# A change to a kernel

A Trainium2 kernel in Tile. Each change is traced through the code before it is run; then its result is given, and at the end why.

## The inputs

From the reference program:

~~~python
kernel_name = 'mk_perceiver_d4_seqx_r4_52ba4f'
~~~

The reference program's inputs, by name, type and shape:

~~~text
x: float32 [16, 64, 256]
ctx_1024: float32 [16, 1601, 256]
mask_BxSxS2_bk1: bool [16, 64, 1601]
mask_1xSxS2_ff0: float32 [1, 64, 1601]
L0_attn_wq: float32 [256, 64]
L0_attn_bq: float32 [64]
L0_attn_wqc: float32 [64, 128]
L0_attn_bqc: float32 [128]
L0_attn_wqr: float32 [256, 128]
L0_attn_bqr: float32 [128]
L0_attn_wkv: float32 [256, 64]
L0_attn_bkv: float32 [64]
L0_attn_wkr: float32 [256, 128]
L0_attn_bkr: float32 [128]
L0_attn_wkc: float32 [64, 128]
L0_attn_bkc: float32 [128]
L0_attn_wv: float32 [64, 256]
L0_attn_bv: float32 [256]
L0_attn_wo: float32 [256, 256]
L0_attn_bo: float32 [256]
L0_ffn_Wg: float32 [8, 256]
L0_ffn_W1: float32 [8, 682, 256]
L0_ffn_W2: float32 [8, 682, 256]
L0_ffn_W3: float32 [8, 256, 682]
L1_xattn_Wq: float32 [256, 512]
L1_xattn_Wk: float32 [256, 512]
L1_xattn_Wv: float32 [256, 512]
L1_xattn_Wo: float32 [512, 256]
L1_xattn_bo: float32 [256]
L1_attn_w_qkv: float32 [768, 256]
L1_attn_b_qkv: float32 [768]
L1_attn_w_out: float32 [256, 256]
L1_attn_b_out: float32 [256]
L1_ffn_w1: float32 [1024, 256]
L1_ffn_conv_w: float32 [1024, 1, 3]
L1_ffn_conv_b: float32 [1024]
L1_ffn_w2: float32 [256, 1024]
L2_xattn_kernel_q: float32 [1, 1, 256, 256]
L2_xattn_kernel_k: float32 [1, 1, 256, 256]
L2_xattn_kernel_v: float32 [1, 1, 256, 256]
L2_xattn_bias_q: float32 [256]
L2_xattn_bias_k: float32 [256]
L2_xattn_bias_v: float32 [256]
L2_attn_Wq: float32 [256, 256]
L2_attn_Wk: float32 [256, 256]
L2_attn_Wv: float32 [256, 256]
L2_attn_Wfc: float32 [256, 256]
L2_attn_bfc: float32 [256]
L2_attn_gamma: float32 [256]
L2_attn_beta: float32 [256]
L2_ffn_wg_red: float32 [16, 256]
L2_ffn_wg: float32 [8, 16]
L2_ffn_w1: float32 [8, 256, 1024]
L2_ffn_b1: float32 [8, 1024]
L2_ffn_w2: float32 [8, 1024, 256]
L2_ffn_b2: float32 [8, 256]
L3_attn_cpe1_w: float32 [256, 1, 3]
L3_attn_cpe1_b: float32 [256]
L3_attn_norm1_g: float32 [256]
L3_attn_norm1_b: float32 [256]
L3_attn_in_w: float32 [256, 256]
L3_attn_in_b: float32 [256]
L3_attn_actp_w: float32 [256, 256]
L3_attn_actp_b: float32 [256]
L3_attn_dwc_w: float32 [256, 1, 3]
L3_attn_dwc_b: float32 [256]
L3_attn_qk_w: float32 [256, 512]
L3_attn_qk_b: float32 [512]
L3_attn_lepe_w: float32 [256, 1, 3]
L3_attn_lepe_b: float32 [256]
L3_attn_out_w: float32 [256, 256]
L3_attn_out_b: float32 [256]
L3_attn_cpe2_w: float32 [256, 1, 3]
L3_attn_cpe2_b: float32 [256]
L3_attn_norm2_g: float32 [256]
L3_attn_norm2_b: float32 [256]
L3_attn_fc1_w: float32 [256, 1024]
L3_attn_fc1_b: float32 [1024]
L3_attn_fc2_w: float32 [1024, 256]
L3_attn_fc2_b: float32 [256]
L3_ffn_router_w: float32 [8, 256]
L3_ffn_w1: float32 [8, 256, 1024]
L3_ffn_w2: float32 [8, 1024, 256]
~~~

## The kernel

This version passes the check below. Parts that the changes do not touch are left out, as marked.

~~~python
import math
import numpy as np
import concourse.bass as bass
import concourse.tile as tile
from concourse import mybir
F32 = mybir.dt.float32
U8 = mybir.dt.uint8
U32 = mybir.dt.uint32
AF = mybir.ActivationFunctionType
ALU = mybir.AluOpType
AX = mybir.AxisListType
PSUM = bass.MemoryType.PSUM
P = 128
B, S, D = 16, 64, 256
# ... lines 15 to 23 left out
E = 8
CAP = max(1, int(1.25 * NTOK / E * 2))
# ... lines 26 to 33 left out
def _constants():
    p = np.arange(P)
    cols, at = [], {}
    def put(name, a):
        a = np.asarray(a, np.float64).reshape(P, -1)
        n = sum(c.shape[1] for c in cols)
        at[name] = (n, a.shape[1])
        cols.append(a)
    same = (p[:, None] // S) == (p[None, :] // S)
# ... lines 43 to 86 left out
def _layout(inp):
# ... lines 88 to 119 left out
    def rows(*mats):
# ... lines 121 to 126 left out
    out["L0_experts"] = rows(
# ... lines 128 to 130 left out
    out["L2_experts"] = rows(a["L2_ffn_w1"], a["L2_ffn_w2"], a["L2_ffn_b1"].reshape(E, 8 * P, 1))
    out["L3_experts"] = rows(a["L3_ffn_w1"], a["L3_ffn_w2"])
    pv = []
    for name, n in _PVEC:
# ... lines 135 to 142 left out
        pv.append(v)
# ... lines 144 to 147 left out
class Net:
# ... lines 149 to 209 left out
    def slot(self, pool, tag, parts):
# ... lines 211 to 213 left out
        for src in parts:
            k, n = src.shape
            full, rest = divmod(k, P)
            nch = full + (rest > 0)
# ... lines 218 to 222 left out
            if rest:
                self.nc.sync.dma_start(v[:rest, full, :], src[full * P :, :])
            views.append(v)
# ... lines 226 to 234 left out
    def layernorm(self, small, src, out, eps=1e-5):
# ... lines 236 to 263 left out
    def ready_all(self):
# ... lines 265 to 267 left out
        for h in range(2):
# ... lines 269 to 278 left out
            parts.append((mv, rs))
# ... lines 280 to 337 left out
    def project_T(self, ps, w, xT, cols, tok):
        n = w.shape[1]
        for kc in range(n):
            self.mm(ps, w[:, kc, cols], xT[:, kc, tok], kc == 0, kc == n - 1)
    def project_N(self, ps, xT, t, w, cols=slice(None)):
        n = w.shape[1]
        for kc in range(n):
            self.mm(ps, xT[:, kc, t * P : (t + 1) * P], w[:, kc, cols], kc == 0, kc == n - 1)
# ... lines 346 to 360 left out
    def L0_xattn(self, _):
        nc, tc = self.nc, self.tc
        with (
            tc.tile_pool(name="l0x", bufs=1) as wk,
            tc.tile_pool(name="l0xm", bufs=4) as small,
        ):
# ... lines 367 to 373 left out
            ):
# ... lines 375 to 379 left out
                def fetch(b):
                    m8 = sp.tile([P, S2], U8, tag="m8", name="m8", bufs=1)
                    nc.sync.dma_start(m8[0:S], self.io["mask0"][b])
                    nc.sync.dma_start(m8[S:P], self.io["mask0"][b])
                    cn, cT = self.load_ctx(b, "ctx_ones")
                    for kc in range(2):
                        state[2 * b + kc] = dict(b=b, kc=kc, cn=cn, cT=cT, m8=m8, S=[])
# ... lines 387 to 399 left out
                def scores(u, c):
# ... lines 401 to 413 left out
                    st["S"].append(Sx)
# ... lines 415 to 439 left out
                def turn(u, c):
                    st = state[u]
                    Sx = st["S"][c]
                    if c == 3:
                        kn = _key_rows(12)
                        ps = self.psum(pst, [P, 4, P], "pst")
                        for j in range(4):
                            self.tr(ps[:kn, j, :], Sx[:, j, 3 * P : 3 * P + kn])
                        st["tail"] = sp.tile([P, 4, P], F32, tag="PTt", name="PTt")
                        self.pinned(nc.scalar.activation(st["tail"][:kn], ps[:kn], AF.Exp))
                    st["PT"] = []
                    for j in range(4):
                        ps = self.psum(pst, [P, 3, P], "pst")
                        for i in range(3):
                            self.tr(ps[:, i, :], Sx[:, j, i * P : (i + 1) * P])
                        PT = sp.tile([P, 3, P], F32, tag="PT", name="PT", bufs=8)
                        self.pinned(nc.scalar.activation(PT, ps, AF.Exp))
                        st["PT"].append(PT)
# ... lines 458 to 501 left out
                fetch(0)
                prepare(0)
                for n in range(N + 9):
                    if n % 8 == 0 and n // 8 + 1 < B:
                        fetch(n // 8 + 1)
# ... lines 507 to 512 left out
                    if 0 <= n - 5 < N:
                        turn(*divmod(n - 5, 4))
# ... lines 515 to 525 left out
    def L1_xattn(self, w):
# ... lines 527 to 530 left out
        with (
            tc.tile_pool(name="l1x", bufs=1) as wk,
            tc.tile_pool(name="l1xm", bufs=4) as small,
        ):
# ... lines 535 to 552 left out
            ):
                self.fixed = True
                qk, cT, cn, top, low, acc, Z, ZT = {}, {}, {}, {}, {}, {}, {}, {}
                tiles, oT = {}, {}
# ... lines 557 to 571 left out
                def scores(b, kt):
# ... lines 573 to 579 left out
                    st = tiles[b, kt] = ring.tile([P, 512], F32, tag="st", name="st")
# ... lines 581 to 586 left out
                def turn(b):
                    ps = self.psum(pst, [P, 4, P], "pst")
                    for g in range(4):
                        self.tr(ps[:, g, :], top[b][:, g * P : (g + 1) * P])
                    nm = small.tile([P, 4], F32, tag="nm", name="nm")
                    pin(nc.vector.tensor_reduce(nm, ps, AX.X, ALU.max, negate=True))
                    top[b] = sp.tile([P, 4, P], F32, tag="diag", name="diag", bufs=1)
                    pin(nc.vector.tensor_tensor(
                        top[b], self.ident.unsqueeze(1).to_broadcast([P, 4, P]),
                        nm.unsqueeze(2).to_broadcast([P, 4, P]), ALU.mult,
                    ))
# ... lines 598 to 602 left out
                def lower(b, kt):
                    kn = _key_rows(kt)
                    st = tiles[b, kt][:kn]
                    pin(nc.vector.tensor_tensor(st, st, low[b][:kn], ALU.add))
                    pin(nc.scalar.activation(st, st, AF.Exp, scale=HD**-0.5))
                def values(b, kt):
                    kn = _key_rows(kt)
                    st = tiles.pop((b, kt))
# ... lines 611 to 658 left out
                def at(t, fn, *args):
                    extra.setdefault(t, []).append((fn, args))
                at(3, self.add_bias, 2)
                for b in range(B):
                    t = NKT * b
                    at(t + NKT, turn, b)
# ... lines 665 to 672 left out
                def fetch(b):
                    (cT[b],) = self.slot(self.stream, "ctxT", (self.io["ctxT"][b],))
# ... lines 675 to 682 left out
                fetch(0)
                for j in range(4):
                    keys(0, j)
                for t in range(NKT * B + LAG + 3):
                    b, kt = divmod(t, NKT)
                    if b + 1 < B and kt == 0:
                        fetch(b + 1)
# ... lines 690 to 704 left out
    def L2_xattn(self, w):
# ... lines 706 to 708 left out
        with (
            tc.tile_pool(name="l2x", bufs=1) as wk,
            tc.tile_pool(name="l2xm", bufs=4) as small,
        ):
# ... lines 713 to 730 left out
            ):
# ... lines 732 to 793 left out
                for b in range(B):
# ... lines 795 to 799 left out
                    two.append((logits(b, kT), v))
# ... lines 801 to 804 left out
    def L3_xattn(self, _):
        nc, tc = self.nc, self.tc
        with (
            tc.tile_pool(name="l3x", bufs=1) as wk,
# ... lines 809 to 902 left out
        py = self.psum(pst, [P, D], "pst")
# ... lines 904 to 918 left out
    def two_values(self, V, t, pp, xT, w, bias):
        n, k = w.shape[1], xT.shape[0]
        bias = bias.rearrange("p (a i f) -> p a i f", i=2, f=16)
        ps = self.psum(pp, [P, 2, 8, 2, 16], "pst")
        for u in range(2):
            for kc in range(n):
                self.mm(
                    ps[:, u].rearrange("p a i f -> p (a i f)"),
                    xT[:, kc, (t + u) * P : (t + u + 1) * P], w[:k, kc, :],
# ... lines 928 to 937 left out
    def L0_attn(self, w):
        nc, tc = self.nc, self.tc
        wq, wkv, wqc, wkc, wqr, wkr, wv, wo = w
        with (
            tc.tile_pool(name="l0a", bufs=1) as wk,
            tc.tile_pool(name="l0am", bufs=4) as small,
            tc.tile_pool(name="l0a_s", bufs=1, space=PSUM) as pss,
        ):
# ... lines 946 to 1021 left out
            ):
# ... lines 1023 to 1048 left out
                def turn(t):
                    Sx = state[t]
                    PT = sp.tile([P, 8, P], F32, tag="PT", name="PT")
                    for g in range(2):
                        ps = self.psum(pst, [P, 4, P], "pst")
                        for i in range(4):
                            self.tr(ps[:, i, :], Sx[:, 4 * g + i, :])
                        self.pinned(nc.scalar.copy(PT[:, 4 * g : 4 * g + 4, :], ps))
                    state[t] = PT
# ... lines 1058 to 1067 left out
                for n in range(NT + 5):
# ... lines 1069 to 1076 left out
                    if 0 <= n - 2 < NT:
                        turn(n - 2)
# ... lines 1079 to 1113 left out
    def L1_attn(self, w):
# ... lines 1115 to 1117 left out
        with (
            tc.tile_pool(name="l1a", bufs=1) as wk,
# ... lines 1120 to 1204 left out
    def L2_attn(self, w):
        nc, tc, pin = self.nc, self.tc, self.pinned
        Wq, Wk, Wv, Wfc = w
        with (
            tc.tile_pool(name="l2a", bufs=1) as wk,
# ... lines 1210 to 1214 left out
        ):
# ... lines 1216 to 1282 left out
            def turn(t):
                ps = self.psum(pst, [P, P], "pst")
                self.tr(ps, Sx[t])
                Sx[t] = sp.tile([P, P], F32, tag="PT", name="PT")
                pin(nc.scalar.copy(Sx[t], ps))
# ... lines 1288 to 1292 left out
            for n in range(NT + 5):
                for lag, fn in (
                    (0, scores), (5, last), (4, back), (3, normal), (2, attend), (1, turn),
                    (0, values),
                ):
                    if 0 <= n - lag < NT:
                        fn(n - lag)
            self.fixed = False
    def first_max(self, small, lg, m, oh):
        nc = self.nc
        shape = [P, NT, E]
        nc.vector.tensor_reduce(m, lg, AX.X, ALU.max)
        nc.vector.tensor_tensor(oh, lg, m.to_broadcast(shape), ALU.is_equal)
        nc.vector.scalar_tensor_tensor(
            oh, oh, -float(E), self.c("iota8").unsqueeze(1).to_broadcast(shape), ALU.mult, ALU.add
        )
        lo = small.tile([P, NT, 1], F32, tag="first", name="first", bufs=2)
        nc.vector.tensor_reduce(lo, oh, AX.X, ALU.min)
        nc.vector.tensor_tensor(oh, oh, lo.to_broadcast(shape), ALU.is_equal)
    def top2(self, small, lg):
        nc = self.nc
        oh = small.tile([P, 2 * NT, E], F32, tag="oh", name="oh")
        gate = small.tile([P, 2 * NT], F32, tag="gate", name="gate")
        m = small.tile([P, 2, NT, 1], F32, tag="m", name="m")
        self.first_max(small, lg, m[:, 0], oh[:, :NT, :])
        lg2 = small.tile([P, NT, E], F32, tag="lg2", name="lg2")
        nc.vector.scalar_tensor_tensor(lg2, oh[:, :NT, :], -BIG, lg, ALU.mult, ALU.add)
        self.first_max(small, lg2, m[:, 1], oh[:, NT:, :])
        e2 = small.tile([P, NT], F32, tag="e2", name="e2")
        nc.vector.tensor_tensor(e2, m[:, 1, :, 0], m[:, 0, :, 0], ALU.subtract)
        nc.scalar.activation(e2, e2, AF.Exp)
        g1, g2 = gate[:, :NT], gate[:, NT:]
        nc.vector.tensor_scalar(g1, e2, 1.0, None, ALU.add)
        nc.vector.reciprocal(g1, g1)
        nc.vector.tensor_tensor(g2, e2, g1, ALU.mult)
        return oh, gate
    def places(self, small, pp, oh, K):
        nc = self.nc
        G, pad = K * NT, 8
        flat = oh.rearrange("p g e -> p (g e)")
        ps = self.psum(pp, [P, G, E], "pst")
        self.mm(ps.rearrange("p g e -> p (g e)"), self.c("ones"), flat)
        within = self.psum(pp, [P, G, E], "pst")
        self.mm(within.rearrange("p g e -> p (g e)"), self.c("tri"), flat)
        cum = [small.tile([P, pad + G, E], F32, tag=f"cum{i}", name="cum") for i in range(2)]
        for c in cum:
            nc.vector.memset(c[:, :pad, :], 0.0)
        nc.vector.tensor_copy(cum[0][:, pad:, :], ps)
        step = 1
        while step < G:
            nc.vector.tensor_tensor(
                cum[1][:, pad:, :], cum[0][:, pad:, :], cum[0][:, pad - step : pad - step + G, :],
                ALU.add,
            )
            cum.reverse()
            step *= 2
        place = small.tile([P, G, E], F32, tag="place", name="place")
        nc.vector.tensor_tensor(place, within, cum[0][:, pad - 1 : pad - 1 + G, :], ALU.add)
        return place, cum[0][:, pad + NT - 1, :], cum[0][:, pad + G - 1, :]
    def slots(self, small, pp, oh, gate, place, count, K, tiles):
        nc = self.nc
        G = K * NT
        full = small.tile([P, E, 8], F32, tag="full", name="full")
        nc.vector.tensor_tensor(
            full, count.unsqueeze(2).to_broadcast([P, E, 8]),
            self.c("steps").unsqueeze(1).to_broadcast([P, E, 8]), ALU.is_gt,
        )
        num = small.tile([P, E], F32, tag="num", name="num")
        nc.vector.tensor_reduce(num, full, AX.X, ALU.add)
        before = full
        nc.vector.tensor_tensor(
            before, num.unsqueeze(1).to_broadcast([P, E, E]),
            self.c("below").rearrange("p (a b) -> p a b", b=E), ALU.mult,
        )
        base = small.tile([P, E], F32, tag="base", name="base")
        nc.vector.tensor_reduce(base, before, AX.X, ALU.add)
        end = small.tile([P, E], F32, tag="end", name="end")
        nc.vector.tensor_tensor(end, base, num, ALU.add)
        past = small.tile([P, tiles, E], F32, tag="past", name="past")
        nc.vector.tensor_tensor(
            past, self.c("iota24")[:, :tiles].unsqueeze(2).to_broadcast([P, tiles, E]),
            end.unsqueeze(1).to_broadcast([P, tiles, E]), ALU.is_ge,
        )
        who = small.tile([P, tiles], F32, tag="who", name="who")
# ... lines 1377 to 1382 stand in the diff
        lo = small.tile([P, G], F32, tag="slot", name="slot")
        nc.vector.tensor_reduce(lo, place, AX.X, ALU.add)
        hi = small.tile([P, G], F32, tag="hi", name="hi")
        nc.vector.tensor_scalar(hi, lo, 1.0 / P, -63.5 / P, ALU.mult, ALU.add)
        nc.vector.tensor_scalar(hi, hi, MAGIC, MAGIC, ALU.add, ALU.subtract)
        nc.vector.scalar_tensor_tensor(lo, hi, -float(P), lo, ALU.mult, ALU.add)
        V = small.tile([P, 3, G, tiles], F32, tag="V", name="V")
        shape = [P, G, tiles]
        nc.vector.tensor_tensor(
            V[:, 2], self.c("iota24")[:, :tiles].unsqueeze(1).to_broadcast(shape),
            hi.unsqueeze(2).to_broadcast(shape), ALU.is_equal,
        )
        nc.gpsimd.tensor_tensor(V[:, 1], V[:, 2], gate.unsqueeze(2).to_broadcast(shape), ALU.mult)
        for k in range(K):
            g = slice(k * NT, (k + 1) * NT)
            nc.vector.tensor_tensor(
                V[:, 0, g], V[:, 2, g], self.c("tok").unsqueeze(2).to_broadcast([P, NT, tiles]),
                ALU.mult,
            )
        ps = self.psum(pp, [P, 3, tiles], "pst")
        for g in range(0, G, 4):
            R = small.tile([P, 4, P], F32, tag="R", name="R", bufs=2)
            nc.vector.tensor_tensor(
                R, self.c("iota128").unsqueeze(1).to_broadcast([P, 4, P]),
                lo[:, g : g + 4].unsqueeze(2).to_broadcast([P, 4, P]), ALU.is_equal,
            )
            for i in range(4):
                self.mm(ps, R[:, i, :], V[:, :, g + i, :], g + i == 0, g + i == G - 1)
        spare = self.c("spare")
        none = small.tile([P, tiles], F32, tag="none", name="none")
        nc.vector.tensor_scalar(none, ps[:, 2, :], -1.0, 1.0, ALU.mult, ALU.add)
        nc.vector.tensor_scalar(none, none, spare, None, ALU.mult)
        token = small.tile([P, tiles], U32, tag="token", name="token")
# ... lines 1416 to 1425 stand in the diff
        def fetch(i, rows):
            W = wp.tile([P, width], F32, tag="W", name="W", bufs=3)
            r = nc.values_load(
                rows[0:1, i : i + 1], [mybir.EngineType.SP], min_val=0, max_val=(E - 1) * P
            )
            for o in (slice(0, cols), slice(cols, width)):
                nc.sync.dma_start(W[:, o], self.io[weights][bass.ds(r, P), o])
            return W
        def gather(i):
            xs = sp.tile([P, D], F32, tag="xs", name="xs", bufs=3)
            nc.gpsimd.indirect_dma_start(
                xs, None, xin, bass.IndirectOffsetOnAxis(token[:, i : i + 1], 0),
                bounds_check=NTOK + SPARE - 1,
            )
            return xs
        def turn(xs):
            ps = self.psum(pst, [P, 2, P], "pst")
            for kc in range(2):
                self.tr(ps[:, kc, :], xs[:, kc * P : (kc + 1) * P])
            xT = sp.tile([P, 2, P], F32, tag="xT", name="xT")
            self.evac(xT, ps)
            return xT
        self.fixed = True
        W, xs = {0: fetch(0, rows)}, [gather(0), gather(1)]
# ... lines 1450 to 1463 stand in the diff
            for c in range(n):
                self.mm(po, hT[:, c, :], W2[:, c, :], c == 0, c == n - 1)
            y = sp.tile([P, D], F32, tag="y", name="y")
            nc.vector.tensor_scalar(y, po, share[:, i : i + 1], None, ALU.mult)
            nc.gpsimd.indirect_dma_start(
# ... lines 1469 to 1474 stand in the diff
                self.x[:, t : t + 2, :],
                total[t * P : (t + 2) * P, :].rearrange("(t p) d -> p t d", p=P),
            )
        if name != "l3":
            self.ready_all()
    def gate_logits(self, name, small, pst):
        nc, pin = self.nc, self.pinned
        xin = self.dram.tile([NTOK + SPARE, D], F32, tag=f"{name}i", name=f"{name}i")
        nc.sync.dma_start(
            xin[NTOK:, :].rearrange("p (a d) -> p a d", d=64),
            self.zero.unsqueeze(1).to_broadcast([P, D // 64, 64]),
        )
        lg = small.tile([P, NT, E], F32, tag="lg", name="lg")
        self.fixed = True
        if name == "l2":
            sq = small.tile([E, 16], F32, tag="sq", name="sq")
            nc.vector.tensor_tensor(sq, self.wg2, self.wg2, ALU.mult)
            nr = small.tile([E, 1], F32, tag="nr", name="nr")
            nc.vector.tensor_reduce(nr, sq, AX.X, ALU.add)
            nc.gpsimd.tensor_tensor(nr, nr, self.c("pow")[:E, 1:2], ALU.pow)
            nc.vector.tensor_scalar(nr, nr, 1e-4, None, ALU.max)
            nc.vector.reciprocal(nr, nr)
            wu = small.tile([E, 16], F32, tag="wu", name="wu")
            nc.vector.tensor_scalar(wu, self.wg2, nr, None, ALU.mult)
            ps = self.psum(pst, [P, E], "pst")
            self.tr(ps[:16, :], wu)
            wuT = small.tile([16, E], F32, tag="wuT", name="wuT")
            nc.vector.tensor_copy(wuT, ps[:16, :])
        turned = {}
        def turn(t):
            nc.sync.dma_start(xin[t * P : (t + 1) * P, :], self.xn[:, t, :])
            ps = self.psum(pst, [P, 2, P], "pst")
            for kc in range(2):
                self.tr(ps[:, kc, :], self.xn[:, t, kc * P : (kc + 1) * P])
            turned[t] = small.tile([P, 2, P], F32, tag="gx", name="gx", bufs=2)
            pin(nc.scalar.copy(turned[t], ps))
        def logits(t):
            xT = turned.pop(t)
            ps = self.psum(pst, [P, P], "pst")
            if name == "l2":
                w = self.gates[:, :, 2 * E : 2 * E + 16]
                for kc in range(2):
                    self.mm(ps[:16, :], w[:, kc, :], xT[:, kc, :], kc == 0, kc == 1)
                xr = small.tile([16, P], F32, tag="xr", name="xr", bufs=2)
                pin(nc.vector.tensor_copy(xr, ps[:16, :]))
                turned[t] = xr
                return
            o = 0 if name == "l0" else E
            for kc in range(2):
                self.mm(ps[:, :E], xT[:, kc, :], self.gates[:, kc, o : o + E], kc == 0, kc == 1)
            pin(nc.vector.tensor_copy(lg[:, t, :], ps[:, :E]))
        def reduced(t):
            if name == "l2":
                ps = self.psum(pst, [P, P], "pst")
                self.mm(ps[:, :E], turned.pop(t), wuT)
                pin(nc.vector.tensor_copy(lg[:, t, :], ps[:, :E]))
        for t in range(NT + 2):
            if t < NT:
                turn(t)
            if 0 <= t - 1 < NT:
                logits(t - 1)
            if 0 <= t - 2 < NT:
                reduced(t - 2)
            if t == 3:
                self.normalise()
        self.fixed = False
        return xin, lg
    def two_choices(self, small, pst, oh, gate, cap=None):
        nc = self.nc
        place, one, count = self.places(small, pst, oh, 2)
        if cap is not None:
            own = small.tile([P, 2 * NT, E], F32, tag="own", name="own")
            nc.vector.tensor_copy(own[:, :NT, :], place[:, :NT, :])
            nc.vector.tensor_tensor(
                own[:, NT:, :], place[:, NT:, :], one.unsqueeze(1).to_broadcast([P, NT, E]),
                ALU.subtract,
            )
            nc.vector.scalar_tensor_tensor(own, own, float(cap), oh, ALU.is_le, ALU.mult)
            kept = small.tile([P, 2 * NT], F32, tag="kept", name="kept")
            nc.vector.tensor_reduce(kept, own, AX.X, ALU.add)
            nc.vector.tensor_tensor(gate, gate, kept, ALU.mult)
        return self.slots(small, pst, oh, gate, place, count, 2, 23)
    def L0_ffn(self, _):
        nc, tc = self.nc, self.tc
        with (
            tc.tile_pool(name="l0f", bufs=1) as wk,
# ... lines 1561 to 1566 left out
        ):
            xin, lg = self.gate_logits("l0", small, pst)
            slots = self.two_choices(small, pst, *self.top2(small, lg))
            def hidden(W, xT):
                W1 = W[:, : 2 * HIDP].rearrange("p (c n) -> p c n", n=HIDP)
                W2 = W[:, 2 * HIDP : 4 * HIDP].rearrange("p (c n) -> p c n", n=HIDP)
                hT = sp.tile([P, NC0, P], F32, tag="hT", name="hT")
                for g in range(0, NC0, 3):
                    p1 = self.psum(psh, [P, 3, P], "p1")
                    p2 = self.psum(psh, [P, 3, P], "p2")
                    for w, ps in ((W1, p1), (W2, p2)):
                        for c in range(3):
                            cols = slice((g + c) * P, (g + c + 1) * P)
                            self.project_T(ps[:, c, :], w, xT, cols, slice(None))
                    s = sp.tile([P, 3, P], F32, tag="s", name="s", bufs=1)
                    nc.scalar.activation(s, p1, AF.Silu)
                    nc.vector.tensor_tensor(hT[:, g : g + 3, :], p2, s, ALU.mult)
                return hT
            self.experts(
                "l0", xin, slots, "L0_experts", 4 * HIDP + NC0 * D, 4 * HIDP, 23, wk, sp, pst, pso, hidden
            )
    def L2_ffn(self, _):
        nc, tc = self.nc, self.tc
        shape = [P, NT, E]
        with (
            tc.tile_pool(name="l2f", bufs=1) as wk,
# ... lines 1593 to 1598 left out
        ):
# ... lines 1600 to 1608 left out
            place, _one, count = self.places(small, pst, oh, 1)
            slots = self.slots(small, pst, oh, score[:, :, 0], place, count, 1, 15)
# ... lines 1611 to 1622 left out
            self.experts(
                "l2", xin, slots, "L2_experts", 4104, 2048, 15, wk, sp, pst, pso,
                self.gelu_hidden(sp, psh, 4096),
            )
    def gelu_hidden(self, sp, psh, bias=None):
        nc = self.nc
        def hidden(W, xT):
            W1 = W[:, :2048].rearrange("p (c n) -> p c n", n=1024)
            hT = sp.tile([P, 8, P], F32, tag="hT", name="hT")
            for g in range(0, 8, 4):
                ps = self.psum(psh, [P, 4, P], "psh")
                for c in range(4):
                    cols = slice((g + c) * P, (g + c + 1) * P)
                    self.project_T(ps[:, c, :], W1, xT, cols, slice(None))
                if bias is None:
                    nc.scalar.activation(hT[:, g : g + 4, :], ps, AF.Gelu)
                else:
                    for c in range(4):
                        b = W[:, bias + g + c : bias + g + c + 1]
                        nc.scalar.activation(hT[:, g + c, :], ps[:, c, :], AF.Gelu, bias=b)
            return hT
        return hidden
    def L3_ffn(self, _):
        nc, tc = self.nc, self.tc
        with (
            tc.tile_pool(name="l3f", bufs=1) as wk,
# ... lines 1649 to 1654 left out
        ):
            xin, lg = self.gate_logits("l3", small, pst)
            slots = self.two_choices(small, pst, *self.top2(small, lg), cap=CAP)
            self.experts(
                "l3", xin, slots, "L3_experts", 4096, 2048, 23, wk, sp, pst, pso,
# ... lines 1660 to 1694 left out
    def quant_x(self, k):
        nc = self.nc
        self.quant_next = k + 1
        if k < NT:
            self.xscale[k] = self.token_scale(self.xn[:, k, :], "xs")
# ... lines 1700 to 1704 left out
        if 0 <= k - 2 < NT:
            xt = self.xn[:, k - 2, :]
            self.pinned(nc.vector.tensor_scalar(
                xt, xt, MAGIC, self.xscale.pop(k - 2)[:, 0:1], ALU.subtract, ALU.mult
# ... lines 1709 to 1715 left out
    def L1_ffn(self, _):
        nc, tc = self.nc, self.tc
        w1, w2 = self.w1, self.w2
        NH, NU, U = 8, 4, 256
        pin = self.pinned
        cw, cb = self.pv("L1_ffn_conv_w"), self.pv("L1_ffn_conv_b")
        with (
            tc.tile_pool(name="l1f", bufs=2) as wk,
            tc.tile_pool(name="l1fs", bufs=2) as sp,
            tc.tile_pool(name="l1f_p", bufs=3, space=PSUM) as pp,
            tc.tile_pool(name="l1f_n", bufs=1, space=PSUM) as pn,
        ):
# ... lines 1728 to 1731 left out
            xT, hT, conv, nat, sc, hb, po = {}, {}, {}, {}, {}, {}, {}
            def turn_x(u):
# ... lines 1734 to 1740 left out
                xT[u] = wk.tile([P, 2, U], F32, tag="xT", name="xT")
                pin(nc.scalar.copy(xT[u], ps))
            def rows(n, i):
                u, g = divmod(n, 4)
                c = 2 * g + i
                return (
                    hT[u][:, c, :].rearrange("p (b s) -> p b s", s=S),
                    conv[n][:, i, :].rearrange("p (b s) -> p b s", s=S), c,
                )
            def first(n):
                u, g = divmod(n, 4)
                if g == 0:
                    hT[u] = wk.tile([P, NH, U], F32, tag="hT", name="hT", bufs=3)
                ps = conv[n] = self.psum(pp, [P, 2, U], "ps")
                for i in range(2):
                    c = 2 * g + i
                    self.project_T(ps[:, i, :], w1, xT[u], slice(c * P, (c + 1) * P), slice(None))
                for i in range(2):
                    o, p, c = rows(n, i)
# ... lines 1760 to 1762 left out
            def outer(n):
                for i in range(2):
                    o, p, c = rows(n, i)
# ... lines 1766 to 1773 left out
            def gate(n):
                u, g = divmod(n, 4)
                o = hT[u][:, 2 * g : 2 * g + 2, :]
                pin(nc.scalar.activation(o, o, AF.Silu))
            def natural(t):
                u, i = divmod(t, 2)
                nat[t] = self.psum(pn, [P, NH, P], "nat")
                for c in range(NH):
                    self.tr(nat[t][:, c, :], hT[u][:, c, i * P : (i + 1) * P])
# ... lines 1783 to 1855 left out
    def L3_attn(self, w):
# ... lines 1857 to 1859 left out
        NH, NU, U = 8, 4, 256
# ... lines 1861 to 1863 left out
        with (
            tc.tile_pool(name="l3a", bufs=NU) as wk,
            tc.tile_pool(name="l3as", bufs=2) as sp,
            tc.tile_pool(name="l3am", bufs=4) as small,
            tc.tile_pool(name="l3a_p", bufs=8, space=PSUM) as pp,
        ):
# ... lines 1870 to 1918 left out
            def norm(conv, tag, extra=None):
                out, nat, due = [], [], None
                ahead = conv(0)
                for u in range(NU + 1):
                    now = None
                    if u < NU:
                        src = ahead
                        if u + 1 < NU:
                            ahead = conv(u + 1)
                        ps = turned(src, to_nat)
                        now = measure(ps)
                        nat.append(ps)
                    if due is not None:
                        n = wk.tile([P, 2, U], F32, tag=tag, name=tag)
                        normal(n, *due)
                        out.append(n)
# ... lines 1935 to 1962 left out
            for u in range(NU):
# ... lines 1964 to 1970 left out
                x0T.append(T("a"))
# ... lines 1972 to 1980 left out
            def first(u):
                x1T.append(T("c"))
# ... lines 1983 to 1992 left out
            for u in range(NU):
                xnT.append(T("b"))
                scaled(xnT[u], turned(n1[u], to_feat), pv("norm1_g"), pv("norm1_b"))
            xi0 = []
            for u in range(NU):
                ps = project(in_w, xnT[u])
                xi0.append(T("a"))
                pin(nc.vector.tensor_tensor(xi0[u], ps, wide(pv("in_b")), ALU.add))
            xi = []
            for u in range(NU):
                xi.append(T("e"))
# ... lines 2004 to 2010 left out
            for u in range(NU):
# ... lines 2012 to 2016 left out
                qT.append(T("d"))
# ... lines 2018 to 2028 left out
                v.append(T("a"))
                pin(nc.scalar.copy(v[u], ps))
                k.append(T("f"))
                pin(nc.vector.scalar_tensor_tensor(k[u], e, 1.0, z, ALU.min, ALU.max))
                lepe.append(self.xn[:, 2 * u : 2 * u + 2, :])
# ... lines 2034 to 2039 left out
            for u in range(NU):
                ps = project(actp_w, xnT[u])
                act.append(T("b"))
                biased(act[u], ps, AF.Silu, pv("actp_b"))
            kvm = {}
            def products(u):
                pk = [self.psum(pp, [P, 2, 2, P], "ps") for _ in range(2)]
                for i in range(2):
                    for c in range(2):
                        for r in range(2):
                            rows, cols = slice(r * S, r * S + S), slice(c * P, (c + 1) * P)
                            self.mm(pk[r][:, i, c, :], k[u][rows, i, cols], v[u][rows, i, cols])
# ... lines 2052 to 2104 left out
            for u in range(NU):
                ps = project(out_w, y[u])
                x2T.append(T("a"))
# ... lines 2108 to 2112 left out
                x3T.append(T("d"))
# ... lines 2114 to 2124 left out
            xn2T, hT = [], {}
            for u in range(NU):
                xn2T.append(T("c"))
                scaled(xn2T[u], turned(n2[u], to_feat), pv("norm2_g"), pv("norm2_b"))
            def hidden(u):
                hT[u] = sp.tile([P, NH, U], F32, tag="hT", name="hT")
                for g in range(0, NH, 2):
                    ps = project(FC1, xn2T[u], g * P)
                    for c in range(2):
                        pin(nc.scalar.activation(
                            hT[u][:, g + c, :], ps[:, c, :], AF.Gelu,
                            bias=pv("fc1_b")[:, g + c : g + c + 1],
                        ))
            def output(u):
                for i in range(2):
                    po = self.psum(pp, [P, D], "ps")
                    self.project_N(po, hT[u], i, FC2)
                    self.finish_x(2 * u + i, po)
            for u in range(NU + 1):
                if u < NU:
                    hidden(u)
# ... lines 2146 to 2152 left out
    def run(self, out, stages=STAGES):
# ... lines 2154 to 2160 left out
        ):
# ... lines 2162 to 2167 left out
            for i, name in enumerate(stages):
# ... lines 2169 to 2171 left out
                getattr(self, name)(held.pop(name))
# ... lines 2173 to 2192 left out
~~~

## The check

Each version is built for the chip and then run in the instruction-level simulator with its race detector on. The run must end, and the outputs must be finite and agree with the reference within bounds. A version can fail by a data race, a semaphore race, a deadlock, NaN or inf, wrong values, a read of memory that it has not written, or a refusal by the build. The simulator fills memory that was never written with NaN and refuses most reads of bytes that still belong to an earlier tile. Tile gives a tile its slot at its first write; tiles of one tag take their slots in the order in which the code first writes them, while other ready work may be reordered; a deadlock over slots is found when the kernel is built.

## Change 1, to the kernel above

~~~diff
--- before.py
+++ after.py
@@ -1377,6 +1377,8 @@
         nc.vector.tensor_reduce(who, past, AX.X, ALU.add)
         rows = small.tile([P, tiles], U32, tag="rows", name="rows")
         nc.vector.tensor_scalar(rows, who, float(E - 1), float(P), ALU.min, ALU.mult)
+        used = small.tile([P, 1], U32, tag="used", name="used")
+        nc.vector.tensor_copy(used, end[:, E - 1 : E])
         nc.vector.tensor_scalar(base, base, float(P), -1.0, ALU.mult, ALU.add)
         nc.vector.tensor_tensor(place, place, base.unsqueeze(1).to_broadcast([P, G, E]), ALU.add)
         nc.vector.tensor_tensor(place, place, oh, ALU.mult)
@@ -1416,10 +1418,10 @@
         nc.vector.tensor_tensor(token, ps[:, 0, :], none, ALU.add)
         share = small.tile([P, tiles], F32, tag="share", name="share")
         nc.vector.tensor_copy(share, ps[:, 1, :])
-        return rows, token, share
+        return rows, token, share, used
     def experts(self, name, xin, slots, weights, width, cols, tiles, wp, sp, pst, pso, hidden):
         nc = self.nc
-        rows, token, share = slots
+        rows, token, share, used = slots
         total = self.dram.tile([NTOK + SPARE, D], F32, tag=f"{name}o", name=f"{name}o")
         nc.sync.dma_start(total[:NTOK, :].rearrange("(t p) d -> p t d", p=P), self.x)
         nc.sync.dma_start(total[NTOK:, :], xin[NTOK:, :])
@@ -1450,14 +1452,12 @@
         rest = sp.tile([P, tiles], U32, tag="rest", name="rest", bufs=1)
         self.pinned(nc.gpsimd.tensor_copy(rest, rows))
         W[1] = fetch(1, rest)
-        xT = turn(xs.pop(0))
-        for i in range(tiles):
-            if i + 2 < tiles:
-                W[i + 2] = fetch(i + 2, rest)
-                xs.append(gather(i + 2))
-            hT = hidden(W[i], xT)
+        xT = [turn(xs.pop(0))]
+        def tile(i, ahead):
+            ahead(i + 2)
+            hT = hidden(W[i], xT.pop())
             if i + 1 < tiles:
-                xT = turn(xs.pop(0))
+                xT.append(turn(xs.pop(0)))
             n = hT.shape[1]
             W2 = W.pop(i)[:, cols : cols + n * D].rearrange("p (c n) -> p c n", n=D)
             po = self.psum(pso, [P, D], "pso")
@@ -1469,6 +1469,17 @@
                 total, bass.IndirectOffsetOnAxis(token[:, i : i + 1], 0), y, None,
                 bounds_check=NTOK + SPARE - 1, compute_op=ALU.add,
             )
+        def ahead(i):
+            if i < tiles:
+                W[i] = fetch(i, rest)
+                xs.append(gather(i))
+        sure = tiles - (E - 1)
+        for i in range(sure):
+            tile(i, ahead)
+        count = nc.values_load(used[0:1, 0:1], min_val=sure, max_val=tiles)
+        for i in range(sure, tiles):
+            with self.tc.If(count > i):
+                tile(i, ahead)
         self.fixed = False
         for t in range(0, NT, 2):
             nc.sync.dma_start(
~~~

### Trace

**Step 1. Hunks in order.**
- Hunk 1 adds `used`, a `[P, 1]` U32 tile from `small` under its own tag, filled by a VectorE copy of `end[:, E - 1 : E]`.
- Hunk 2 makes `slots` return four values and `experts` unpack four.
- Hunk 3 turns the loop body into `tile(i, ahead)`. `xT` becomes a one-entry list, and the prefetch of `W` and `xs` moves into a callback.
- Hunk 4 defines `ahead`, runs `sure = tiles - (E - 1)` trips unconditionally, loads `count` into registers, and puts each of the last seven trips under `tc.If(count > i)`.

**Step 2. The copy into `used`: legality and source.** `end` is written by `nc.vector.tensor_tensor(end, base, num, ALU.add)` before the new line. The later in-place write is `tensor_scalar(base, base, ...)`, which alters `base`, not `end`. Input and output are in SBUF, so the PSUM write rules do not apply. The value is a small whole number, at most 23, so fp32 holds it exactly. The read-after-write from `end` to `used` is on one engine. The Trainium skill's VectorE page warns that the pipeline flush does not make such a read safe without a wait. Both operands are Tile tiles, and Tile records that dependency and emits its wait. The growth is one padded small tile; the pool total cannot be formed, because its lines are left out.

**Step 3. Does `end[:, 7]` equal the number of tiles in use?** `full` compares `count` with `steps`, and `num` sums the eight results, so `num` should be each expert's tile count. `base` is the sum of `num` weighted by `below`, and `end` is `base + num`. `past` marks tile j as past expert e when `j >= end[e]`, and `who` sums those marks. For tile j at or beyond `end[7]`, `who` is 8, which `rows` clamps to 7. So `end[7]` is the first tile that belongs to no expert. The construction of `steps` and `below` is in left-out lines, but `who` already relies on `end` having this meaning.

**Step 4. Are the bounds `min_val=sure, max_val=tiles` true?** The calls use K = 2 with 23 tiles and K = 1 with 15. NTOK is B·S = 16·64 = 1024.
- For K = 2 there are 2048 assignments, so the sum of ceilings over 128 is at least 16, and `sure` = 23 − 7 = 16. Eight ceilings over a total of 2048 add at most 7, giving 23.
- For K = 1 the range is 8 to 15, and `sure` = 8.

L3 has a capacity. There `two_choices` multiplies `gate` by `kept` but passes the uncapped `place` and `count` to `slots`, so the bound holds there as well.

**Step 5. Do skipped tiles matter to the values?** A tile at or beyond `count` has no slot with a token. Its column of `ps[:, 2, :]` is zero, so `none` becomes `spare`, and its token indices are spare rows. Its `share` column is zero, and the scatter adds zero times the result. The final read takes `total[t * P : (t + 2) * P, :]` for t below NT, which are real token rows only. Skipping changes no row that is read.

**Step 6. The loop by hand for 23 tiles.** Before it, `W` holds 0 and 1, `xs` holds 0 and 1, and then `xs` 0 is turned into `xT`.
- i = 0: `ahead(2)` fills W[2] and appends xs 2. `hidden(W[0], xT.pop())` empties the list, and xs 1 is turned and appended.
- i = 15: `ahead(17)` runs, `hidden` takes W[15], and xs 16 is turned. W[16], W[17], xs 17 and the `xT` for 16 are now live, all written unconditionally.
- i = 16, under If: `ahead(18)` writes W[18] and xs 18, W[16] is used, and xs 17 is turned.
- i = 17, under If: it reads the `xT` made inside If 16. W[18], made inside If 16, is read first in If 18.
- i = 22: `ahead(24)` does nothing, `i + 1 < tiles` is false, and `xT` ends empty.

Python's lists follow the traced order, whatever the branch does at run time. The order of operations in a trip matches the old loop.

**Step 7. Can a taken block read a tile that a skipped block should have written?** The tests are `count > 16`, `count > 17` and so on, against one value. If `count > i` holds, every smaller test held too. With count = 20, Ifs 16 to 19 run. If 18 would have prefetched W[20] and If 19 W[21], and neither is used. If 18 reads W[18] from If 16, which ran. With count = 16 no block runs, and the prefetched W[16] and W[17] remain unread. No unwritten bytes reach a computation.

**Step 8. Is a slot cycle possible?** `W` has three buffers. In If 16 the write of W[18] needs the slot of W[15], whose last reader is in unconditional trip 15. In If 17, W[19] needs W[16]'s slot, last read in If 16. `xs` also has three: xs 18 needs the slot of xs 15, turned in trip 14. No block needs a slot held by a later block. The other tiles (`hT`, `y`, the PSUM tiles) keep the old order; their pools' sizes are unseen. Since a block is scheduled as one unit, its instructions cannot be interleaved with those of other trips, but no mutual wait appears.

**Step 9. Does the branch reach every engine?** `fetch` restricts its load to `[mybir.EngineType.SP]`, whereas the new call names no engine list. Work in a block runs on SP, Pool, PE, ScalarE and VectorE, so the value must be on all of them, and an unrestricted load fits that. `used` has its one writer from step 2, and Tile orders the loads behind it. `rest` is still read only for SP.

**Step 10. Semaphores around a skipped branch.** The blocks contain SP loads, Pool gathers and Pool scatter-adds. The scatter-adds accumulate into `total`, and the Trainium skill's DMA page warns that an accumulating DMA beside another access of the same bytes loses writes unless the earlier DMA's semaphore is awaited. All accesses are to the one Tile tile `total`, and the final read comes after the last If in traced order, so Tile owns those waits. Tile offers `tc.If` with all semaphores generated. How it settles a tile made in one block and read in another is not shown; nor are the lines of `pinned`, `mm` and `evac`, whose ordering under `self.fixed = True` may span blocks. That stays the open risk, with no printed line pointing to a failure.

**Step 11. Names.** The local `tile` shadows the imported module only inside `experts`, where `.tile(` is always a pool attribute. All three callers hand `slots` to `experts` whole, so the four-value tuple unpacks. `count` in `experts` clashes with nothing printed.

**Step 12. Weighing.** Values, bounds, slots and first writes all close on printed lines. The riskiest new access is the read of W[18] in If 18 after its fetch in If 16. It closes through the monotone test `with self.tc.If(count > i):`. What remains is the builder's handling of tiles and pinned order across conditional blocks, which would show as a deadlock or a refusal. The forecast is a pass, with moderate confidence.

Verdict before the run: it passes the check (chance of passing: 57 in 100).

### Result

The version passed the check.

## Why change 1 passed

A near version deadlocked:

~~~text
DeadlockException: Deadlock detected!
Tile W_11801 (needed by I-11800, BassTileConditionalBlock from kernel.py::1482) is waiting for a slot of tag 'W' (without tag= or offset=, a tile's tag is its name) of pool 'l0f' (bufs=3); all of that tag's slots are held by W_11578, W_11647, W_11731.
If the tiles on a line above must be live at the same time, raise bufs= for their tag or give some of them another tag.
  line 2204, in kernel: build(nc, arrays)
  line 2197, in build: with tile.TileContext(nc) as tc:
~~~

From that version to this one:

~~~diff
--- before.py
+++ after.py
@@ -1478,10 +1478,7 @@
             tile(i, ahead)
         count = nc.values_load(used[0:1, 0:1], min_val=sure, max_val=tiles)
-        def more(i):
-            if i < tiles:
-                with self.tc.If(count > i):
-                    tile(i, ahead)
-                    more(i + 1)
-        more(sure)
+        for i in range(sure, tiles):
+            with self.tc.If(count > i):
+                tile(i, ahead)
         self.fixed = False
         for t in range(0, NT, 2):
~~~

Each guarded trip except the last two fetches one more `W` tile through `ahead(i + 2)`, while tag `W` has `bufs=3`. The slot must come from a tile whose last reader lies in an already finished unit.

In the passing version that holds. `for i in range(sure, tiles):` opens the blocks one after another. In the 23-tile case, block 16 takes the slot of W[15], last read in unconditional trip 15. Block 17 takes W[16]'s slot, whose last reader is in block 16, already closed.

The near version calls `more(i + 1)` inside `with self.tc.If(count > i):`, so block 17 lies within block 16. The Tile rule for `If` is that everything inside is scheduled as a discrete unit. W[16] is then not released before block 16 ends, and block 16 cannot end without the inner fetch. The message fits this: `W_11801` is needed by a `BassTileConditionalBlock`, with all three `W` slots held. The held tiles are likely W[16], W[17] and W[18], and `W_11801` likely W[19]: the gaps between the four ids are 69, 84 and 70, and the longest fits the load of `count`, which is traced between the fetches of W[17] and W[18]; the message gives no trip numbers.

Values survive because skipped tiles add only zeros to spare rows, and because `count > i` is monotone: a taken block implies that all earlier ones ran.

The trace in hindsight. The forecast was right. Step 8 decided it: "No block needs a slot held by a later block" together with "In If 17, W[19] needs W[16]'s slot, last read in If 16" is the property that the nested version loses. Steps 5 and 7 close the value side. Recounted: 2048 assignments give 16 to 23 tiles, 1024 give 8 to 15, and `sure` is 16 and 8. Steps 3 and 4 lean on left-out lines for `steps`, `below` and `NTOK`. Steps 8 and 10 left open unseen pool sizes and how the builder treats pinned order and tiles passed between blocks; the pass settles those for this build and simulator. A run on the chip is not run.

To carry over. When loop trips move under `tc.If`, check for every rotating tag whose tiles are written in one trip and read in a later one that each new tile finds a free slot: one never used, as a larger `bufs=` can give, or one last read in unconditional code before the blocks or in a block already closed; nesting the blocks keeps such tiles held while the inner one asks for another.
